# A change to a kernel

A Trainium2 kernel in raw Bass. Each change is traced through the code before it is run; then its result is given, and at the end why.

## The inputs

From the reference program:

~~~python
kernel_name = 'mk_adj_preln_d2_adj_r2_b007f1'
~~~

The reference program's inputs, by name, type and shape:

~~~text
x: float32 [64, 128, 128]
adj: float32 [128, 128]
L0_gnn_Wg0: float32 [128, 128]
L0_gnn_bg0: float32 [128]
L0_gnn_Wg1: float32 [128, 128]
L0_gnn_bg1: float32 [128]
L0_gnn_Wih: float32 [4, 512, 128]
L0_gnn_Whh: float32 [4, 512, 128]
L0_gnn_bih: float32 [4, 512]
L0_gnn_bhh: float32 [4, 512]
L1_gnn_W: float32 [3, 128, 128]
L1_gnn_bias: float32 [128]
~~~

## The kernel

This version passes the check below.

~~~python
from collections import namedtuple
from contextlib import ExitStack
import concourse.bass as bass
from concourse import mybir
F32 = mybir.dt.float32
F32R = mybir.dt.float32r
ALU = mybir.AluOpType
ACT = mybir.ActivationFunctionType
B, T, D = 64, 128, 128
G = 16
GROUPS = B // G
HB = G // 2
STREAMS = 2
PACK = 512 // T
QUARTERS = 4
HBANKS = HB // PACK
EPS = 1e-5
ADJ_PARTS = 3
I, F, C, O = range(4)
FIRST_STEP = (I, C, O)
LATER_STEP = (I, C, F, O)
F_READ = LATER_STEP.index(F) + 1
SKIPS = (1, 2, 3, 4)
def lstm_units():
    units = []
    for p in SKIPS:
        chunks = max(1, (T // p) * HB // 512)
        nw = (T // p) // chunks
        for c in range(chunks):
            for j in range(p):
                for s in range(STREAMS):
                    units.append((p, s, j, c * nw, nw, FIRST_STEP if j == 0 else LATER_STEP))
    return units
UNITS = lstm_units()
GATES_BEFORE = [sum(len(u[5]) for u in UNITS[:k]) for k in range(len(UNITS) + 1)]
GATES = GATES_BEFORE[-1]
STEPS_OF = [2 if u[5] == FIRST_STEP else 4 for u in UNITS]
STEPS_BEFORE = [sum(STEPS_OF[:k]) for k in range(len(UNITS) + 1)]
STEPS = STEPS_BEFORE[-1]
def last_unit(k, s):
    return next((n for n in range(k - 1, -1, -1) if UNITS[n][1] == s), None)
LAST_OF = [last_unit(len(UNITS), s) for s in range(STREAMS)]
ADJP, OUTP = "adj", "out"
Plan = namedtuple("Plan", [
    "at",
    "after_f",
    "chunks",
    "read_after",
    "read_ahead",
    "out_before",
])
def both(n):
    return (ADJP, n), (OUTP, n - 1)
START = {(1, 1): ((ADJP, 0),), (2, 0): both(1), (2, 1): both(2), (2, 2): both(3),
         (3, 0): both(4), (3, 1): both(5), (3, 2): both(6)}
STEADY = Plan(
    at={**START, (4, 0): both(7), (4, 1): both(8), (4, 2): both(9), (5, 0): both(10), (5, 1): ((OUTP, 10),),
        (7, 4): ((ADJP, 11),), (9, 0): both(12), (10, 1): ((OUTP, 12),),
        (13, 4): ((ADJP, 13),), (15, 0): both(14), (15, 2): both(15), (16, 1): ((OUTP, 15),)},
    after_f=(11, 13), chunks=((0, 3), (3, 3), (6, 3), (9, 2), (11, 2), (13, 3)),
    read_after={2: 0, 3: 1, 4: 2, 5: 3}, read_ahead={10: 4, 16: 5}, out_before={7: 4, 11: 5, 17: 6})
LATE = Plan(
    at={**START, (4, 0): ((OUTP, 6),), (7, 4): ((ADJP, 7),), (9, 0): both(8), (10, 1): ((OUTP, 8),),
        (13, 4): ((ADJP, 9),), (15, 0): both(10), (15, 2): both(11), (16, 1): ((OUTP, 11),)},
    after_f=(7, 9), chunks=((0, 3), (3, 3), (6, 1), (7, 2), (9, 3), (12, 4)),
    read_after={2: 0, 3: 1, 4: 2}, read_ahead={10: 3, 16: 4}, out_before={7: 3, 11: 4, 17: 5})
CHUNKS = len(STEADY.chunks)
TAIL = range(LATE.chunks[-1][0], G)
NORM_AT, SPLIT_AT = 0, 2
CELL_EARLY = (1, 2, 15)
def chunk_of(plan, n):
    c = next(c for c, (first, size) in enumerate(plan.chunks) if first <= n < first + size)
    return c, n == plan.chunks[c][0], n == sum(plan.chunks[c]) - 1
LN_STATS_AT = {4 + k: range(3 * k, min(3 * k + 3, G)) for k in range(6)}
LN_COMBINE_AT = 10
LN_APPLY_AT = {12 + k: (2 * k, 2 * k + 1) for k in range(G // 2)}
LN_RELU_AT = {15: 0, 19: 1}
def program(nc, x_tbd, adj_t, wg0, bg0_col, wg1, bg1, wih_t, whh_t, bih_t, bhh_t, w_l1, bias, out_tbd):
    with ExitStack() as ctx:
        def sb(name, shape, dt=F32):
            return ctx.enter_context(nc.sbuf_tensor(name, shape, dt))
        def sem(name):
            return ctx.enter_context(nc.semaphore(name))
        X = sb("X", [T, B, D])
        H0 = sb("H0", [T, G, D])
        H3 = sb("H3", [T, G, D])
        H3H = sb("H3H", [T, HB, D], F32R)
        H3L = sb("H3L", [T, HB, D], F32R)
        U = sb("U", [128, STREAMS, HB * T])
        Z = sb("Z", [128, STREAMS, HB * T])
        Y = sb("Y", [T, STREAMS, HB * D])
        UK = sb("UK", [128, 4, ADJ_PARTS * T])
        HH = sb("HH", [128, STREAMS, T, HB], F32R)
        HL = sb("HL", [128, STREAMS, T, HB], F32R)
        SH = sb("SH", [128, STREAMS, 512], F32R)
        SL = sb("SL", [128, STREAMS, 512], F32R)
        GT = sb("GT", [128, STREAMS, 4, 512])
        CS = sb("CS", [128, STREAMS, 512])
        IC = sb("IC", [128, STREAMS, 512])
        TC = sb("TC", [128, STREAMS, 512])
        HT = sb("HT", [128, STREAMS, 512])
        WI = sb("WI", [D, 4, 4 * D])
        WH = sb("WH", [D, 3, 4 * D])
        WIH = sb("WIH", [D, 4, 4 * D], F32R)
        WIL = sb("WIL", [D, 4, 4 * D], F32R)
        WHH = sb("WHH", [D, 3, 4 * D], F32R)
        WHL = sb("WHL", [D, 3, 4 * D], F32R)
        ADJ = sb("ADJ", [T, T])
        ADJ3 = sb("ADJ3", [T, ADJ_PARTS, T])
        ADJ3H = sb("ADJ3H", [T, ADJ_PARTS, T], F32R)
        ADJ3L = sb("ADJ3L", [T, ADJ_PARTS, T], F32R)
        WG0 = sb("WG0", [D, D])
        WG1 = sb("WG1", [D, D])
        WL1 = sb("WL1", [D, ADJ_PARTS, D])
        BG0 = sb("BG0", [D, 1])
        BG0T = sb("BG0T", [D, T])
        BG1 = sb("BG1", [T, D])
        BIAS = sb("BIAS", [T, D])
        BI = sb("BI", [D, 16])
        BH = sb("BH", [D, 16])
        BG = sb("BG", [D, 16])
        ONES = sb("ONES", [T, D])
        IDENT = sb("IDENT", [128, 128])
        IDENTR = sb("IDENTR", [128, 128], F32R)
        ST1 = sb("ST1", [T, G, 6])
        MINUS1 = sb("MINUS1", [T, G])
        SHIFT1 = sb("SHIFT1", [T, G])
        VE1 = sb("VE1", [T, G])
        RS1 = sb("RS1", [T, G])
        ST2 = sb("ST2", [T, G, 6])
        MINUS2 = sb("MINUS2", [T, G])
        SHIFT2 = sb("SHIFT2", [T, HB])
        LN = sb("LN", [T, 5, G])
        VE2 = sb("VE2", [T, G])
        RS2 = sb("RS2", [T, G])
        NHALF = sb("NHALF", [T, G])
        PS = ctx.enter_context(nc.psum_tensor("PS", [128, 8, 512], F32))
        x_quarter = [sem(f"x_quarter{q}") for q in range(QUARTERS)]
        x_rest = sem("x_rest")
        w_adj = sem("w_adj")
        w_gcn = sem("w_gcn")
        w_lstm = sem("w_lstm")
        w_late = sem("w_late")
        consts = sem("consts")
        split_w = sem("split_w")
        bias_ready = sem("bias_ready")
        rowsum_mm = sem("rowsum_mm")
        bn1 = sem("bn1")
        ln_step = sem("ln_step")
        var1 = sem("var1")
        rs1 = sem("rs1")
        shift1 = sem("shift1")
        norm1 = sem("norm1")
        h0_first = sem("h0_first")
        h0_ready = sem("h0_ready")
        u_mm = sem("u_mm")
        u_sb = sem("u_sb")
        z_mm = sem("z_mm")
        z_sb = sem("z_sb")
        h1_ready = sem("h1_ready")
        y_mm = sem("y_mm")
        y_sb = sem("y_sb")
        out_ready = sem("out_ready")
        v_mm = sem("v_mm")
        h_high = sem("h_high")
        h_low = sem("h_low")
        gate_mm = sem("gate_mm")
        gate_act = sem("gate_act")
        lstm_step = sem("lstm_step")
        cell_ready = sem("cell_ready")
        tanh_ready = sem("tanh_ready")
        h_out = sem("h_out")
        t_mm = sem("t_mm")
        x2_ready = sem("x2_ready")
        bn2 = sem("bn2")
        var2 = sem("var2")
        rs2 = sem("rs2")
        shift2 = sem("shift2")
        norm2 = sem("norm2")
        h3_first = sem("h3_first")
        h3_high = sem("h3_high")
        h3_second = sem("h3_second")
        xb_ready = sem("xb_ready")
        uk_mm = sem("uk_mm")
        uk_sb = sem("uk_sb")
        out_mm = sem("out_mm")
        stored = sem("stored")
        COMBINE = 5
        def bank(s, n):
            return PS[:, 4 * s + n, :]
        def as_batches(ap):
            return ap.rearrange("p (b t) -> p b t", b=PACK)
        def windows(h, s, p, j, w0, nw):
            first = p * w0 + j
            return h[:, s, first:first + p * (nw - 1) + 1:p, :]
        def wait_apart(eng, sem, count, met, met_count):
            count = count if isinstance(count, int) else eng.snap(count)
            eng.wait_ge(met, met_count)
            eng.wait_ge(sem, count)
        block = ctx.enter_context(nc.Block())
        @block.sync
        def _(sp):
            for q in range(QUARTERS):
                part = slice(q * G // QUARTERS, (q + 1) * G // QUARTERS)
                sp.dma_start(X[:, part, :], x_tbd[:, part, :]).then_inc(x_quarter[q], 16)
                if q == 0:
                    sp.dma_start(ADJ[:, :], adj_t).then_inc(w_adj, 16)
            sp.dma_start(WG0[:, :], wg0).then_inc(w_gcn, 16)
            sp.dma_start(BG0[:, :], bg0_col).then_inc(w_gcn, 16)
            sp.dma_start(WG1[:, :], wg1).then_inc(w_gcn, 16)
            sp.dma_start(BG1[:, :], bg1.rearrange("(a n) -> a n", a=1).broadcast_to([T, D])).then_inc(w_gcn, 16)
            sp.dma_start(BI[:, :], bih_t).then_inc(w_gcn, 16)
            sp.dma_start(BH[:, :], bhh_t).then_inc(w_gcn, 16)
            sp.dma_start(WI[:, :, :], wih_t).then_inc(w_lstm, 16)
            sp.dma_start(WH[:, :, :], whh_t).then_inc(w_lstm, 16)
            sp.dma_start(WL1[:, :, :], w_l1).then_inc(w_late, 16)
            sp.dma_start(BIAS[:, :], bias.rearrange("(a n) -> a n", a=1).broadcast_to([T, D])).then_inc(w_late, 16)
            for g in range(1, GROUPS):
                sp.dma_start(X[:, g * G:(g + 1) * G, :], x_tbd[:, g * G:(g + 1) * G, :]).then_inc(x_rest, 16)
            def store(i, plan):
                for c, (first, size) in enumerate(plan.chunks):
                    sp.wait_ge(out_ready, CHUNKS * i + c + 1)
                    part = bass.ds(i * G + first, size)
                    sp.dma_start(out_tbd[:, part, :], X[:, part, :]).then_inc(stored, 16)
            with sp.Fori(0, GROUPS - 2) as i:
                store(i, STEADY)
            store(GROUPS - 2, LATE)
            store(GROUPS - 1, STEADY)
            sp.wait_ge(stored, 16 * GROUPS * CHUNKS)
        @block.gpsimd
        def _(pool):
            pool.memset(ONES[:, :], 1.0).then_inc(consts, 1)
            pool.memset(NHALF[:, :], -0.5).then_inc(consts, 1)
            def rstd(ve, var, count, rs, done, lo, hi):
                pool.wait_ge(var, count)
                pool.tensor_tensor(rs[:, lo:hi], ve[:, lo:hi], NHALF[:, lo:hi], ALU.pow).then_inc(done, 1)
            pool.wait_ge(consts, 2)
            for q in range(QUARTERS):
                part = slice(q * G // QUARTERS, (q + 1) * G // QUARTERS)
                rstd(VE1, var1, 2 * q + 2, RS1, rs1, part.start, part.stop)
                pool.wait_ge(rs1, q + 1)
                pool.tensor_tensor(SHIFT1[:, part], MINUS1[:, part], RS1[:, part], ALU.mult).then_inc(shift1, 1)
            pool.wait_ge(w_lstm, 32)
            done = 0
            for p in range(4):
                pairs = [(WI[:, p, :], WIH[:, p, :], WIL[:, p, :])]
                if p:
                    pairs.append((WH[:, p - 1, :], WHH[:, p - 1, :], WHL[:, p - 1, :]))
                for w, high, low in pairs:
                    pool.tensor_copy(high, w).then_inc(split_w, 1)
                    done += 1
                    pool.wait_ge(split_w, done)
                    pool.tensor_tensor(low, w, high.bitcast(F32), ALU.subtract).then_inc(split_w, 1)
                    done += 1
            pool.memset(IDENT[:, :], 0.0).then_inc(consts, 1)
            pool.wait_ge(consts, 3)
            pool.affine_select(out=IDENT[:, :], in_=IDENT[:, :], compare_op=ALU.not_equal, fill=1.0,
                               base=0, pattern=[[-1, 128]], channel_multiplier=1).then_inc(consts, 1)
            pool.wait_ge(consts, 4)
            pool.tensor_copy(IDENTR[:, :], IDENT[:, :]).then_inc(consts, 1)
            pool.wait_ge(w_adj, 16)
            for k, (op, sign) in enumerate(((ALU.is_equal, 1), (ALU.is_gt, 1), (ALU.is_gt, -1))):
                pool.affine_select(out=ADJ3[:, k, :], in_=ADJ[:, :], compare_op=op, fill=0.0,
                                   base=0, pattern=[[-sign, T]], channel_multiplier=sign).then_inc(consts, 1)
            pool.wait_ge(consts, 8)
            pool.tensor_copy(ADJ3H[:, :, :], ADJ3[:, :, :]).then_inc(consts, 1)
            pool.wait_ge(consts, 9)
            pool.tensor_tensor(ADJ3L[:, :, :], ADJ3[:, :, :], ADJ3H[:, :, :].bitcast(F32),
                               ALU.subtract).then_inc(consts, 1)
            pool.wait_ge(w_late, 32)
            def group(i, more):
                if more:
                    rstd(VE1, var1, 2 * (QUARTERS + i + 1), RS1, rs1, 0, G)
                for s in range(STREAMS):
                    rstd(VE2, var2, 2 * STREAMS * i + 2 * s + 2, RS2, rs2, HB * s, HB * s + HB)
                    if s == 0:
                        pool.wait_ge(rs2, STREAMS * i + 1)
                        pool.tensor_tensor(SHIFT2[:, :], MINUS2[:, 0:HB], RS2[:, 0:HB], ALU.mult).then_inc(shift2, 1)
                for s in range(STREAMS):
                    if s == 0:
                        pool.wait_ge(h3_first, HB * i + HB)
                    else:
                        pool.wait_ge(norm2, HB * i + HB)
                    part = bass.ds(i * G + s * HB, HB)
                    pool.tensor_tensor(X[:, part, :], X[:, part, :],
                                       BIAS[:, :].unsqueeze(1).broadcast_to([T, HB, D]),
                                       ALU.add).then_inc(xb_ready, 1)
            with pool.Fori(0, GROUPS - 1) as i:
                group(i, True)
            group(GROUPS - 1, False)
        @block.tensor
        def _(pe):
            def graph_u(s, g):
                first = isinstance(g, int) and g == 0
                if not first:
                    pe.wait_ge(h0_ready, STREAMS * (g - 1) + s + 1)
                for n in range(HB):
                    if first:
                        pe.wait_ge(h0_first, HB * s + n + 1)
                    mm = pe.matmul(as_batches(bank(s, 2 + n // PACK))[:, n % PACK, :],
                                   H0[:, s * HB + n, :], ADJ[:, :], start=True, stop=True)
                    if n % PACK == PACK - 1:
                        mm.then_inc(u_mm, 1)
            def graph_z(s, g, after_transpose):
                for n in range(HBANKS):
                    pe.wait_ge(u_sb, 2 * HBANKS * g + s * HBANKS + n + 1)
                    if after_transpose:
                        pe.wait_ge(x2_ready, 2 * HBANKS * (g - 1) + s * HBANKS + n + 1)
                    pe.matmul(bank(s, n), WG0[:, :], U[:, s, 512 * n:512 * n + 512],
                              start=True, stop=True).then_inc(z_mm, 1)
            def graph_y(s, g):
                for n in range(HB):
                    if n % PACK == 0:
                        pe.wait_ge(h1_ready, 2 * HBANKS * g + s * HBANKS + n // PACK + 1)
                    mm = pe.matmul(as_batches(bank(s, 2 + n // PACK))[:, n % PACK, :],
                                   Z[:, s, T * n:T * n + T], WG1[:, :], start=True, stop=True)
                    if n % PACK == PACK - 1:
                        mm.then_inc(y_mm, 1)
            def graph_v(s, g):
                for n in range(HB):
                    if n % PACK == 0:
                        pe.wait_ge(y_sb, 2 * HBANKS * g + s * HBANKS + n // PACK + 1)
                    mm = pe.matmul(as_batches(bank(s, n // PACK))[:, n % PACK, :],
                                   Y[:, s, D * n:D * n + D], ADJ[:, :], start=True, stop=True)
                    if n % PACK == PACK - 1:
                        mm.then_inc(v_mm, 1)
            def unit(k, i, plan):
                p, s, j, w0, nw, gates = UNITS[k]
                prev = last_unit(k, s)
                n = nw * HB
                if prev is None:
                    pe.wait_ge(h_high, 2 * HBANKS * i + HBANKS * (s + 1))
                    pe.wait_ge(h_low, 2 * HBANKS * i + HBANKS * (s + 1))
                if s == 0 and j == 0 and w0 == 0 and isinstance(i, int) and i == 0:
                    pe.wait_ge(split_w, 4 * p - 2)
                if plan and k in plan.out_before:
                    pe.wait_ge(out_ready, CHUNKS * (i - 1) + plan.out_before[k])
                x_high, x_low = windows(HH, s, p, j, w0, nw), windows(HL, s, p, j, w0, nw)
                for m, q in enumerate(gates):
                    for what, b in plan.at.get((k, m), ()) if plan else ():
                        last_piece(what, b, i - 1, k, plan)
                    if j == 0 and p > 1 and m == 0:
                        pe.wait_ge(lstm_step, STEPS * i + STEPS_BEFORE[prev] + STEPS_OF[prev])
                    if prev is not None:
                        read = UNITS[prev][5].index(q) if q in UNITS[prev][5] else 0
                        pe.wait_ge(gate_act, GATES * i + GATES_BEFORE[prev] + read + 1)
                    dst = bank(s, q)[:, 0:n].rearrange("p (w b) -> p w b", b=HB)
                    cols = slice(q * D, q * D + D)
                    pe.matmul(dst, WIH[:, p - 1, cols], x_high, start=True, stop=False)
                    pe.matmul(dst, WIL[:, p - 1, cols], x_high, start=False, stop=False)
                    if j == 0 and p > 1 and m == 0:
                        pe.wait_ge(h_out, len(UNITS) * i + prev + 1)
                    mm = pe.matmul(dst, WIH[:, p - 1, cols], x_low, start=False, stop=(j == 0))
                    if j == 0:
                        mm.then_inc(gate_mm, 1)
                if j > 0:
                    pe.wait_ge(lstm_step, STEPS * i + STEPS_BEFORE[prev] + STEPS_OF[prev])
                    for q in gates:
                        dst = bank(s, q)[:, 0:n]
                        cols = slice(q * D, q * D + D)
                        pe.matmul(dst, WHH[:, p - 2, cols], SH[:, s, 0:n], start=False, stop=False)
                        pe.matmul(dst, WHL[:, p - 2, cols], SH[:, s, 0:n], start=False, stop=False)
                        if q == gates[0]:
                            pe.wait_ge(h_out, len(UNITS) * i + prev + 1)
                        pe.matmul(dst, WHH[:, p - 2, cols], SL[:, s, 0:n], start=False,
                                  stop=True).then_inc(gate_mm, 1)
                for what, b in plan.at.get((k, len(gates)), ()) if plan else ():
                    last_piece(what, b, i - 1, k, plan)
            def transpose_h(s, i):
                pe.wait_ge(lstm_step, STEPS * i + STEPS_BEFORE[LAST_OF[s] + 1])
                for n in range(HB):
                    dst = as_batches(bank(s, n // PACK))[:, n % PACK, :]
                    pe.matmul(dst, HH[:, s, :, n], IDENTR[:, :], start=True, stop=False)
                    if n == 0:
                        pe.wait_ge(h_out, len(UNITS) * i + LAST_OF[s] + 1)
                    mm = pe.matmul(dst, HL[:, s, :, n], IDENTR[:, :], start=False, stop=True)
                    if n % PACK == PACK - 1:
                        mm.then_inc(t_mm, 1)
            def last_uk(g, n, ps):
                if n < HB:
                    pe.wait_ge(h3_first, HB * g + n + 1)
                elif n == HB:
                    pe.wait_ge(h3_second, g + 1)
                dst = ps[:, 0:ADJ_PARTS * T]
                adj, adj_high, adj_low = (a[:, :, :].rearrange("p k t -> p (k t)") for a in (ADJ3, ADJ3H, ADJ3L))
                if n < HB:
                    pe.matmul(dst, H3[:, n, :], adj, start=True, stop=True).then_inc(uk_mm, 1)
                else:
                    pe.matmul(dst, H3H[:, n - HB, :], adj_high, start=True, stop=False)
                    pe.matmul(dst, H3H[:, n - HB, :], adj_low, start=False, stop=False)
                    pe.matmul(dst, H3L[:, n - HB, :], adj_high, start=False, stop=True).then_inc(uk_mm, 1)
            def last_out(g, n, ps, plan):
                c, first, last = chunk_of(plan, n)
                pe.wait_ge(uk_sb, G * g + n + 1)
                for k in range(ADJ_PARTS):
                    mm = pe.matmul(as_batches(ps)[:, n - plan.chunks[c][0], :], UK[:, n % 4, k * T:(k + 1) * T],
                                   WL1[:, k, :], start=(k == 0), stop=(k == ADJ_PARTS - 1))
                if last:
                    mm.then_inc(out_mm, 1)
            def last_piece(what, n, g, k, plan):
                c, first, last = chunk_of(plan, n)
                if what == ADJP:
                    if n in plan.after_f:
                        pe.wait_ge(gate_act, GATES * g + GATES + GATES_BEFORE[last_unit(k, 0)] + F_READ)
                    elif n:
                        pe.wait_ge(uk_sb, G * g + n)
                    last_uk(g, n, bank(0, F))
                else:
                    if n in plan.after_f:
                        pe.wait_ge(gate_act, GATES * g + GATES + GATES_BEFORE[last_unit(k, 1)] + F_READ)
                    elif first and n:
                        pe.wait_ge(out_ready, CHUNKS * g + c)
                    last_out(g, n, bank(1, F), plan)
            pe.wait_ge(w_adj, 16)
            graph_u(0, 0)
            pe.wait_ge(consts, 2)
            pe.matmul(bank(0, 0)[:, 0:T], ONES[:, :], ADJ[:, :], start=True, stop=True).then_inc(rowsum_mm, 1)
            graph_u(1, 0)
            pe.wait_ge(bias_ready, 2)
            pe.wait_ge(w_gcn, 6 * 16)
            for s in range(STREAMS):
                graph_z(s, 0, False)
            for s in range(STREAMS):
                graph_y(s, 0)
            for s in range(STREAMS):
                graph_v(s, 0)
            def units(i, plan):
                for k in range(len(UNITS)):
                    unit(k, i, plan)
            def next_graph(i):
                pe.wait_ge(gate_act, GATES * i + GATES_BEFORE[LAST_OF[0]] + len(LATER_STEP))
                graph_u(0, i + 1)
                transpose_h(0, i)
                pe.wait_ge(gate_act, GATES * i + GATES)
                graph_u(1, i + 1)
                transpose_h(1, i)
                graph_z(0, i + 1, True)
                graph_z(1, i + 1, True)
                for s in range(STREAMS):
                    graph_y(s, i + 1)
                for s in range(STREAMS):
                    graph_v(s, i + 1)
            units(0, None)
            pe.wait_ge(consts, 10)
            pe.wait_ge(w_late, 32)
            next_graph(0)
            with pe.Fori(1, GROUPS - 1) as i:
                units(i, STEADY)
                next_graph(i)
            i = GROUPS - 1
            units(i, LATE)
            ring = [bank(0, 2), bank(0, 3), bank(1, 2), bank(1, 3)]
            pe.wait_ge(gate_act, GATES * i + GATES_BEFORE[LAST_OF[0]] + len(LATER_STEP))
            last_uk(i - 1, TAIL[0], ring[0])
            transpose_h(0, i)
            last_uk(i - 1, TAIL[1], ring[1])
            pe.wait_ge(gate_act, GATES * i + GATES)
            last_uk(i - 1, TAIL[2], ring[2])
            last_out(i - 1, TAIL[0], ring[3], LATE)
            transpose_h(1, i)
            last_uk(i - 1, TAIL[3], ring[0])
            for n in TAIL[1:]:
                last_out(i - 1, n, ring[3], LATE)
            out_ring = [bank(0, 0), bank(0, 1), bank(1, 0), bank(1, 1)]
            lag = 2
            for n in range(G + lag):
                if n == 3:
                    pe.wait_ge(out_ready, CHUNKS * i)
                if n < G:
                    last_uk(i, n, ring[n % 4])
                if n >= lag:
                    c, first, last = chunk_of(STEADY, n - lag)
                    if first and c >= 4:
                        pe.wait_ge(out_ready, CHUNKS * i + c - 3)
                    last_out(i, n - lag, out_ring[c % 4], STEADY)
        @block.scalar
        def _(act):
            def relu_h0(s, g):
                act.wait_ge(norm1, G * (g - 1) + HB * (s + 1))
                part = H0[:, s * HB:(s + 1) * HB, :]
                act.activation(part, part, ACT.Relu).then_inc(h0_ready, 1)
            def copy_u(s, g):
                for n in range(HBANKS):
                    act.wait_ge(u_mm, 2 * HBANKS * g + s * HBANKS + n + 1)
                    act.activation(U[:, s, 512 * n:512 * n + 512], bank(s, 2 + n), ACT.Copy).then_inc(u_sb, 1)
            def relu_z(s, g):
                for n in range(HBANKS):
                    act.wait_ge(z_sb, 2 * HBANKS * g + s * HBANKS + n + 1)
                    part = Z[:, s, 512 * n:512 * n + 512]
                    act.activation(part, part, ACT.Relu).then_inc(h1_ready, 1)
            def high_h(s, g):
                for n in range(HBANKS):
                    act.wait_ge(v_mm, 2 * HBANKS * g + s * HBANKS + n + 1)
                    act.activation(HH[:, s, :, n * PACK:(n + 1) * PACK].rearrange("p t b -> p b t"),
                                   as_batches(bank(s, n)), ACT.Relu).then_inc(h_high, 1)
            def norm_relu_h3(i, batches):
                act.wait_ge(shift2, i + 1)
                for b in batches:
                    act.activation(H3[:, b, :], X[:, i * G + b, :], ACT.Relu,
                                   bias=SHIFT2[:, b:b + 1], scale=RS2[:, b:b + 1]).then_inc(h3_first, 1)
            def copy_uk(g, n, ps):
                act.wait_ge(uk_mm, G * g + n + 1)
                act.activation(UK[:, n % 4, :], ps[:, 0:ADJ_PARTS * T], ACT.Copy).then_inc(uk_sb, 1)
            act.wait_ge(consts, 2)
            act.activation(TC[:, 0, 0:G], NHALF[:, :], ACT.Sigmoid)
            for b in range(G):
                if b % (G // QUARTERS) == 0:
                    act.wait_ge(shift1, b // (G // QUARTERS) + 1)
                act.activation(H0[:, b, :], X[:, b, :], ACT.Relu, bias=SHIFT1[:, b:b + 1],
                               scale=RS1[:, b:b + 1]).then_inc(h0_first, 1)
            copy_u(0, 0)
            copy_u(1, 0)
            for part in (relu_z, high_h):
                part(0, 0)
                part(1, 0)
            act.wait_ge(bias_ready, 1)
            def unit(k, i, plan):
                p, s, j, w0, nw, gates = UNITS[k]
                prev = last_unit(k, s)
                n = nw * HB
                if p == 1 and prev is not None:
                    act.wait_ge(lstm_step, STEPS * i + STEPS_BEFORE[prev] + STEPS_OF[prev] - 1)
                for m, q in enumerate(gates):
                    for what, b in plan.at.get((k, m), ()) if plan else ():
                        if what == ADJP:
                            copy_uk(i - 1, b, bank(0, F))
                    act.wait_ge(gate_mm, GATES * i + GATES_BEFORE[k] + m + 1)
                    act.activation(GT[:, s, q, 0:n], bank(s, q)[:, 0:n],
                                   ACT.Tanh if q == C else ACT.Sigmoid,
                                   bias=BG[:, 4 * (p - 1) + q:4 * (p - 1) + q + 1]).then_inc(gate_act, 1)
                for what, b in plan.at.get((k, len(gates)), ()) if plan else ():
                    if what == ADJP:
                        copy_uk(i - 1, b, bank(0, F))
                if plan is LATE and k == len(UNITS) - 1:
                    copy_uk(i - 1, TAIL[0], bank(0, 2))
                act.wait_ge(cell_ready, len(UNITS) * i + k + 1)
                act.activation(TC[:, s, 0:n], CS[:, s, 0:n], ACT.Tanh).then_inc(tanh_ready, 1)
            def units(i, more, plan):
                for k in range(len(UNITS)):
                    unit(k, i, plan)
                    if more and k in LN_RELU_AT:
                        relu_h0(LN_RELU_AT[k], i + 1)
            def next_graph(i):
                for part in (copy_u, relu_z):
                    part(0, i + 1)
                    part(1, i + 1)
                norm_relu_h3(i, range(HB))
                high_h(0, i + 1)
                high_h(1, i + 1)
            units(0, True, None)
            next_graph(0)
            with act.Fori(1, GROUPS - 1) as i:
                units(i, True, STEADY)
                next_graph(i)
            i = GROUPS - 1
            units(i, False, LATE)
            ring = [bank(0, 2), bank(0, 3), bank(1, 2), bank(1, 3)]
            for n in TAIL[1:]:
                copy_uk(i - 1, n, ring[(n - TAIL[0]) % 3])
            ahead = 3
            norm_relu_h3(i, range(ahead))
            for n in range(G):
                if n + ahead < HB:
                    norm_relu_h3(i, [n + ahead])
                copy_uk(i, n, ring[n % 4])
        @block.vector
        def _(dve):
            def stats1(g, batches):
                for b in batches:
                    dve.bn_stats(ST1[:, b, :], X[:, g * G + b, :]).then_inc(bn1, 1)
            def combine(st, done, count, before, minus, ve, var, lo, hi):
                diff, total, spread, square, both = (LN[:, n, lo:hi] for n in range(5))
                dve.wait_ge(done, count)
                dve.tensor_tensor(diff, st[:, lo:hi, 1], st[:, lo:hi, 4], ALU.subtract).then_inc(ln_step, 1)
                dve.tensor_tensor(total, st[:, lo:hi, 1], st[:, lo:hi, 4], ALU.add).then_inc(ln_step, 1)
                dve.tensor_tensor(spread, st[:, lo:hi, 2], st[:, lo:hi, 5], ALU.add).then_inc(ln_step, 1)
                dve.wait_ge(ln_step, before + 1)
                dve.tensor_tensor(square, diff, diff, ALU.mult).then_inc(ln_step, 1)
                dve.wait_ge(ln_step, before + 2)
                dve.tensor_scalar(minus[:, lo:hi], total, -0.5, None, ALU.mult).then_inc(var, 1)
                dve.wait_ge(ln_step, before + 4)
                dve.scalar_tensor_tensor(out=both, in0=square, scalar=D / 4, in1=spread,
                                         op0=ALU.mult, op1=ALU.add).then_inc(ln_step, 1)
                dve.wait_ge(ln_step, before + 5)
                dve.tensor_scalar(ve[:, lo:hi], both, 1 / D, EPS, ALU.mult, ALU.add).then_inc(var, 1)
            def norm_h0(g, ready, batches):
                dve.wait_ge(rs1, ready)
                for b in batches:
                    dve.tensor_scalar(H0[:, b, :], X[:, g * G + b, :], MINUS1[:, b:b + 1], RS1[:, b:b + 1],
                                      ALU.add, ALU.mult).then_inc(norm1, 1)
            def bias_z(s, g):
                for n in range(HBANKS):
                    dve.wait_ge(z_mm, 2 * HBANKS * g + s * HBANKS + n + 1)
                    dve.tensor_tensor(as_batches(Z[:, s, 512 * n:512 * n + 512]), as_batches(bank(s, n)),
                                      BG0T[:, :].unsqueeze(1).broadcast_to([128, PACK, T]),
                                      ALU.add).then_inc(z_sb, 1)
            def bias_y(s, g):
                for n in range(HBANKS):
                    dve.wait_ge(y_mm, 2 * HBANKS * g + s * HBANKS + n + 1)
                    dve.tensor_tensor(as_batches(Y[:, s, 512 * n:512 * n + 512]), as_batches(bank(s, 2 + n)),
                                      BG1[:, :].unsqueeze(1).broadcast_to([128, PACK, D]),
                                      ALU.add).then_inc(y_sb, 1)
            def low_h(s, g):
                for n in range(HBANKS):
                    dve.wait_ge(h_high, 2 * HBANKS * g + s * HBANKS + n + 1)
                    part = slice(n * PACK, (n + 1) * PACK)
                    dve.scalar_tensor_tensor(out=HL[:, s, :, part].rearrange("p t b -> p b t"),
                                             in0=as_batches(bank(s, n)), scalar=0.0,
                                             in1=HH[:, s, :, part].rearrange("p t b -> p b t").bitcast(F32),
                                             op0=ALU.max, op1=ALU.subtract).then_inc(h_low, 1)
            def unit_cell(k, i):
                p, s, j, w0, nw, gates = UNITS[k]
                n = nw * HB
                done = GATES * i + GATES_BEFORE[k]
                steps = STEPS * i + STEPS_BEFORE[k]
                dve.wait_ge(gate_act, done + 2)
                if j == 0:
                    dve.tensor_tensor(CS[:, s, 0:n], GT[:, s, I, 0:n], GT[:, s, C, 0:n],
                                      ALU.mult).then_inc(cell_ready, 1)
                    return
                dve.tensor_tensor(IC[:, s, 0:n], GT[:, s, I, 0:n], GT[:, s, C, 0:n],
                                  ALU.mult).then_inc(lstm_step, 1)
                dve.wait_ge(gate_act, done + 3)
                dve.tensor_tensor(CS[:, s, 0:n], GT[:, s, F, 0:n], CS[:, s, 0:n],
                                  ALU.mult).then_inc(lstm_step, 1)
                dve.wait_ge(lstm_step, steps + 2)
                dve.tensor_tensor(CS[:, s, 0:n], IC[:, s, 0:n], CS[:, s, 0:n],
                                  ALU.add).then_inc(cell_ready, 1)
            def hidden_parts(k):
                p, s, j, w0, nw, gates = UNITS[k]
                n = nw * HB
                if j == p - 1:
                    return (windows(HH, s, p, j, w0, nw), windows(HL, s, p, j, w0, nw),
                            HT[:, s, 0:n].rearrange("p (w b) -> p w b", b=HB))
                return SH[:, s, 0:n], SL[:, s, 0:n], HT[:, s, 0:n]
            def unit_hidden(k, i):
                p, s, j, w0, nw, gates = UNITS[k]
                n = nw * HB
                steps = STEPS * i + STEPS_BEFORE[k] + STEPS_OF[k]
                high, low, full = hidden_parts(k)
                dve.wait_ge(tanh_ready, len(UNITS) * i + k + 1)
                dve.tensor_tensor(HT[:, s, 0:n], GT[:, s, O, 0:n], TC[:, s, 0:n],
                                  ALU.mult).then_inc(lstm_step, 1)
                dve.wait_ge(lstm_step, steps - 1)
                dve.tensor_copy(high, full).then_inc(lstm_step, 1)
            def unit_low(k, i):
                high, low, full = hidden_parts(k)
                dve.wait_ge(lstm_step, STEPS * i + STEPS_BEFORE[k] + STEPS_OF[k])
                dve.tensor_tensor(low, full, high.bitcast(F32), ALU.subtract).then_inc(h_out, 1)
            def add_x(s, i):
                for n in range(HBANKS):
                    dve.wait_ge(t_mm, 2 * HBANKS * i + s * HBANKS + n + 1)
                    part = bass.ds(i * G + s * HB + n * PACK, PACK)
                    dve.tensor_tensor(X[:, part, :], as_batches(bank(s, n)), X[:, part, :],
                                      ALU.add).then_inc(x2_ready, 1)
            def stats2(s, i):
                wait_apart(dve, x2_ready, 2 * HBANKS * i + HBANKS * (s + 1), x_quarter[0], 16)
                for b in range(s * HB, s * HB + HB):
                    dve.bn_stats(ST2[:, b, :], X[:, i * G + b, :]).then_inc(bn2, 1)
            def combine2(s, i, more):
                combine(ST2, bn2, G * i + HB * (s + 1), COMBINE * (QUARTERS + 3 * i + s + (1 if more else 0)),
                        MINUS2, VE2, var2, s * HB, s * HB + HB)
            def norm_h3(i):
                dve.wait_ge(rs2, STREAMS * i + 2)
                for b in range(HB, G):
                    dve.tensor_scalar(H3[:, b, :], X[:, i * G + b, :], MINUS2[:, b:b + 1], RS2[:, b:b + 1],
                                      ALU.add, ALU.mult).then_inc(norm2, 1)
            def split_h3(i):
                wait_apart(dve, norm2, HB * i + HB, x_quarter[0], 16)
                dve.tensor_scalar(H3H[:, :, :], H3[:, HB:G, :], 0.0, None, ALU.max).then_inc(h3_high, 1)
                wait_apart(dve, h3_high, i + 1, x_quarter[0], 16)
                dve.scalar_tensor_tensor(out=H3L[:, :, :], in0=H3[:, HB:G, :], scalar=0.0,
                                         in1=H3H[:, :, :].bitcast(F32),
                                         op0=ALU.max, op1=ALU.subtract).then_inc(h3_second, 1)
            def add_out(g, c, ps, plan):
                first, size = plan.chunks[c]
                dve.wait_ge(out_mm, CHUNKS * g + c + 1)
                dve.wait_ge(xb_ready, STREAMS * g + (first + size - 1) // HB + 1)
                part = bass.ds(g * G + first, size)
                dve.tensor_tensor(X[:, part, :], as_batches(ps)[:, 0:size, :], X[:, part, :],
                                  ALU.add).then_inc(out_ready, 1)
            for q in range(QUARTERS):
                lo, hi = q * G // QUARTERS, (q + 1) * G // QUARTERS
                dve.wait_ge(x_quarter[q], 16)
                stats1(0, range(lo, hi))
                combine(ST1, bn1, hi, COMBINE * q, MINUS1, VE1, var1, lo, hi)
            dve.wait_ge(w_gcn, 6 * 16)
            dve.tensor_tensor(BG[:, :], BI[:, :], BH[:, :], ALU.add).then_inc(bias_ready, 1)
            dve.wait_ge(rowsum_mm, 1)
            dve.tensor_scalar(BG0T[:, :], bank(0, 0)[:, 0:T], BG0[:, 0:1], None, ALU.mult).then_inc(bias_ready, 1)
            dve.wait_ge(bias_ready, 2)
            for part in (bias_z, bias_y, low_h):
                part(0, 0)
                part(1, 0)
            dve.wait_ge(x_rest, 16 * (GROUPS - 1))
            def units(i, more, plan):
                for k in range(len(UNITS)):
                    if plan and k in plan.read_ahead:
                        add_out(i - 1, plan.read_ahead[k], bank(1, F), plan)
                    if k not in CELL_EARLY:
                        unit_cell(k, i)
                    if plan and k in plan.read_after:
                        add_out(i - 1, plan.read_after[k], bank(1, F), plan)
                    if more and k in LN_STATS_AT:
                        stats1(i + 1, LN_STATS_AT[k])
                    if more and k == LN_COMBINE_AT:
                        combine(ST1, bn1, G * i + 2 * G, COMBINE * (QUARTERS + 3 * i),
                                MINUS1, VE1, var1, 0, G)
                    if more and k in LN_APPLY_AT:
                        norm_h0(i + 1, QUARTERS + i + 1, LN_APPLY_AT[k])
                    unit_hidden(k, i)
                    if k + 1 in CELL_EARLY:
                        unit_cell(k + 1, i)
                    unit_low(k, i)
                    if plan and k == NORM_AT:
                        norm_h3(i - 1)
                    if plan and k == SPLIT_AT:
                        split_h3(i - 1)
            def next_graph(i):
                add_x(0, i)
                stats2(0, i)
                add_x(1, i)
                bias_z(0, i + 1)
                combine2(0, i, True)
                bias_z(1, i + 1)
                bias_y(0, i + 1)
                bias_y(1, i + 1)
                stats2(1, i)
                low_h(0, i + 1)
                combine2(1, i, True)
                low_h(1, i + 1)
            units(0, True, None)
            next_graph(0)
            with dve.Fori(1, GROUPS - 1) as i:
                units(i, True, STEADY)
                next_graph(i)
            i = GROUPS - 1
            units(i, False, LATE)
            add_x(0, i)
            stats2(0, i)
            combine2(0, i, False)
            add_x(1, i)
            stats2(1, i)
            combine2(1, i, False)
            add_out(i - 1, CHUNKS - 1, bank(1, 3), LATE)
            norm_h3(i)
            split_h3(i)
            out_ring = [bank(0, 0), bank(0, 1), bank(1, 0), bank(1, 1)]
            for c in range(CHUNKS):
                add_out(i, c, out_ring[c % 4], STEADY)
def kernel(**inputs):
    import numpy as np
    import concourse.bacc as bacc
    from concourse import mybir as _mybir
    from concourse.bass_utils import run_bass_kernel_spmd
    a = {k: np.asarray(v) for k, v in inputs.items()}
    def gates_t(w):
        return w.transpose(2, 0, 1)
    laid_out = {
        "x_tbd": a["x"].transpose(1, 0, 2),
        "adj_t": a["adj"].T,
        "wg0": a["L0_gnn_Wg0"],
        "bg0_col": a["L0_gnn_bg0"].reshape(D, 1),
        "wg1": a["L0_gnn_Wg1"],
        "bg1": a["L0_gnn_bg1"],
        "wih_t": gates_t(a["L0_gnn_Wih"]),
        "whh_t": gates_t(a["L0_gnn_Whh"][1:]),
        "bih_t": a["L0_gnn_bih"].reshape(16, D).T,
        "bhh_t": a["L0_gnn_bhh"].reshape(16, D).T,
        "w_l1": a["L1_gnn_W"].transpose(1, 0, 2),
        "bias": a["L1_gnn_bias"],
    }
    nc = bacc.Bacc("TRN2", target_bir_lowering=False, num_devices=1)
    arrays, args = {}, []
    for name, v in laid_out.items():
        v = np.ascontiguousarray(v)
        arrays[name] = v
        args.append(nc.dram_tensor(name, v.shape, _mybir.dt.from_np(v.dtype), kind="ExternalInput").ap())
    args.append(nc.dram_tensor("out_tbd", (T, B, D), _mybir.dt.float32, kind="ExternalOutput").ap())
    program(nc, *args)
    r = run_bass_kernel_spmd(nc, [arrays], core_ids=[0])
    return np.ascontiguousarray(r.results[0]["out_tbd"].transpose(1, 0, 2))
~~~

## The check

Each version is built for the chip and then run in the instruction-level simulator with its race detector on. The run must end, and the outputs must be finite and agree with the reference within bounds. A version can fail by a data race, a semaphore race, a deadlock, NaN or inf, wrong values, a read of memory that it has not written, or a refusal by the build. The simulator fills memory that was never written with NaN and refuses most reads of bytes that still belong to an earlier tile.

## Change 1, to the kernel above

~~~diff
--- before.py
+++ after.py
@@ -114,6 +114,8 @@
         WL1 = sb("WL1", [D, ADJ_PARTS, D])
         BG0 = sb("BG0", [D, 1])
         BG0T = sb("BG0T", [D, T])
+        FLOOR0 = sb("FLOOR0", [D, T])
+        YBIAS = sb("YBIAS", [T, D])
         BG1 = sb("BG1", [T, D])
         BIAS = sb("BIAS", [T, D])
         BI = sb("BI", [D, 16])
@@ -145,6 +147,7 @@
         split_w = sem("split_w")
         bias_ready = sem("bias_ready")
         rowsum_mm = sem("rowsum_mm")
+        ybias_mm = sem("ybias_mm")
         bn1 = sem("bn1")
         ln_step = sem("ln_step")
         var1 = sem("var1")
@@ -157,7 +160,6 @@
         u_sb = sem("u_sb")
         z_mm = sem("z_mm")
         z_sb = sem("z_sb")
-        h1_ready = sem("h1_ready")
         y_mm = sem("y_mm")
         y_sb = sem("y_sb")
         out_ready = sem("out_ready")
@@ -311,7 +313,7 @@
             def graph_y(s, g):
                 for n in range(HB):
                     if n % PACK == 0:
-                        pe.wait_ge(h1_ready, 2 * HBANKS * g + s * HBANKS + n // PACK + 1)
+                        pe.wait_ge(z_sb, 2 * HBANKS * g + s * HBANKS + n // PACK + 1)
                     mm = pe.matmul(as_batches(bank(s, 2 + n // PACK))[:, n % PACK, :],
                                    Z[:, s, T * n:T * n + T], WG1[:, :], start=True, stop=True)
                     if n % PACK == PACK - 1:
@@ -418,8 +420,11 @@
             graph_u(1, 0)
             pe.wait_ge(bias_ready, 2)
             pe.wait_ge(w_gcn, 6 * 16)
-            for s in range(STREAMS):
-                graph_z(s, 0, False)
+            pe.matmul(bank(1, 0)[:, 0:D], BG0T[:, :], WG1[:, :], start=True, stop=True).then_inc(ybias_mm, 1)
+            pe.wait_ge(bias_ready, 3)
+            graph_z(0, 0, False)
+            pe.wait_ge(bias_ready, 4)
+            graph_z(1, 0, False)
             for s in range(STREAMS):
                 graph_y(s, 0)
             for s in range(STREAMS):
@@ -483,11 +488,6 @@
                 for n in range(HBANKS):
                     act.wait_ge(u_mm, 2 * HBANKS * g + s * HBANKS + n + 1)
                     act.activation(U[:, s, 512 * n:512 * n + 512], bank(s, 2 + n), ACT.Copy).then_inc(u_sb, 1)
-            def relu_z(s, g):
-                for n in range(HBANKS):
-                    act.wait_ge(z_sb, 2 * HBANKS * g + s * HBANKS + n + 1)
-                    part = Z[:, s, 512 * n:512 * n + 512]
-                    act.activation(part, part, ACT.Relu).then_inc(h1_ready, 1)
             def high_h(s, g):
                 for n in range(HBANKS):
                     act.wait_ge(v_mm, 2 * HBANKS * g + s * HBANKS + n + 1)
@@ -510,9 +510,8 @@
                                scale=RS1[:, b:b + 1]).then_inc(h0_first, 1)
             copy_u(0, 0)
             copy_u(1, 0)
-            for part in (relu_z, high_h):
-                part(0, 0)
-                part(1, 0)
+            high_h(0, 0)
+            high_h(1, 0)
             act.wait_ge(bias_ready, 1)
             def unit(k, i, plan):
                 p, s, j, w0, nw, gates = UNITS[k]
@@ -541,9 +540,8 @@
                     if more and k in LN_RELU_AT:
                         relu_h0(LN_RELU_AT[k], i + 1)
             def next_graph(i):
-                for part in (copy_u, relu_z):
-                    part(0, i + 1)
-                    part(1, i + 1)
+                copy_u(0, i + 1)
+                copy_u(1, i + 1)
                 norm_relu_h3(i, range(HB))
                 high_h(0, i + 1)
                 high_h(1, i + 1)
@@ -592,13 +590,13 @@
                 for n in range(HBANKS):
                     dve.wait_ge(z_mm, 2 * HBANKS * g + s * HBANKS + n + 1)
                     dve.tensor_tensor(as_batches(Z[:, s, 512 * n:512 * n + 512]), as_batches(bank(s, n)),
-                                      BG0T[:, :].unsqueeze(1).broadcast_to([128, PACK, T]),
-                                      ALU.add).then_inc(z_sb, 1)
+                                      FLOOR0[:, :].unsqueeze(1).broadcast_to([128, PACK, T]),
+                                      ALU.max).then_inc(z_sb, 1)
             def bias_y(s, g):
                 for n in range(HBANKS):
                     dve.wait_ge(y_mm, 2 * HBANKS * g + s * HBANKS + n + 1)
                     dve.tensor_tensor(as_batches(Y[:, s, 512 * n:512 * n + 512]), as_batches(bank(s, 2 + n)),
-                                      BG1[:, :].unsqueeze(1).broadcast_to([128, PACK, D]),
+                                      YBIAS[:, :].unsqueeze(1).broadcast_to([128, PACK, D]),
                                       ALU.add).then_inc(y_sb, 1)
             def low_h(s, g):
                 for n in range(HBANKS):
@@ -688,7 +686,11 @@
             dve.tensor_tensor(BG[:, :], BI[:, :], BH[:, :], ALU.add).then_inc(bias_ready, 1)
             dve.wait_ge(rowsum_mm, 1)
             dve.tensor_scalar(BG0T[:, :], bank(0, 0)[:, 0:T], BG0[:, 0:1], None, ALU.mult).then_inc(bias_ready, 1)
-            dve.wait_ge(bias_ready, 2)
+            dve.tensor_scalar(FLOOR0[:, :], bank(0, 0)[:, 0:T], BG0[:, 0:1], -1.0,
+                              ALU.mult, ALU.mult).then_inc(bias_ready, 1)
+            dve.wait_ge(ybias_mm, 1)
+            dve.tensor_tensor(YBIAS[:, :], bank(1, 0)[:, 0:D], BG1[:, :], ALU.add).then_inc(bias_ready, 1)
+            dve.wait_ge(bias_ready, 4)
             for part in (bias_z, bias_y, low_h):
                 part(0, 0)
                 part(1, 0)
~~~

### Trace

1. Hunks in order.
- New SBUF tensors FLOOR0 [D, T] and YBIAS [T, D].
- New semaphore `ybias_mm`; `h1_ready` removed.
- `graph_y` waits on `z_sb` instead of `h1_ready`.
- PE prologue: new matmul BG0T × WG1 into bank(1, 0), then waits `bias_ready` 3 and 4 before the two `graph_z` calls.
- ACT: `relu_z` removed, with its calls in the prologue and in `next_graph`.
- DVE: `bias_z` is a max with FLOOR0; `bias_y` adds YBIAS.
- DVE prologue: FLOOR0 from bank(0, 0), a wait on `ybias_mm`, YBIAS from bank(1, 0), and a final wait of 4.

2. Algebra. Let B = BG0T = rowsum[t]·bg0[d]. The old Z was relu(z + B), and the old Y was ZᵀWG1 + BG1. The new Z is max(z, −B), and relu(z + B) = max(z, −B) + B. So Y needs the extra term BᵀWG1. The added matmul has stationary BG0T [D, T] and moving WG1 [D, D]. It gives BG0Tᵀ·WG1 of shape [T, D], the layout of BG1 and Y. `YBIAS = bank(1, 0)[:, 0:D] + BG1` holds the whole constant. FLOOR0 multiplies by BG0 and then by −1.0, an exact negation of B. The sum is only regrouped in fp32, which costs rounding in proportion to |B|.

3. Do shape and batch alignment match? `as_batches` views 512 columns as 4 batches of T columns. FLOOR0 is broadcast over the batch dimension as BG0T was. YBIAS is broadcast over four batches of D columns, with t on partitions, as BG1 was. Both match.

4. Legality. FLOOR0's instruction has one PSUM tensor, an SBUF [128, 1] fp32 pointer scalar and an immediate. The Trainium skill's page on DVE scalar operands allows pointer scalars and says an immediate is fp32 whatever the other scalar is. YBIAS and the max each take one PSUM and one SBUF tensor, so the limit of one PSUM tensor input holds. The new matmul is fp32 on both sides with 128 output columns, 512 bytes inside one 2 KiB bank, with start=True.

5. Values of `bias_ready`. Every increment is on DVE, in program order: BG 1, BG0T 2, FLOOR0 3, YBIAS 4. DVE is a strict FIFO. ACT waits 1 (BG), and PE waits 2, 3 and 4. Each threshold names one prefix of a single engine's stream, so no different increment can meet it.

6. Does the new matmul read finished bytes? BG0T is covered by `pe.wait_ge(bias_ready, 2)`. WG1 is covered by `pe.wait_ge(w_gcn, 6 * 16)`, the full count of all six DMAs. Its destination is bank(1, 0), physical bank 4. Earlier PE writes went to banks 2 and 3 (`graph_u(0, 0)`), 0 (rowsum) and 6 and 7 (`graph_u(1, 0)`). ACT's `copy_u` reads banks 2, 3, 6 and 7. Nothing else touches bank 4.

7. Could `graph_z(0, 0)` overwrite bank 0 while DVE still reads the row sums? BG0T and FLOOR0 both read bank(0, 0). PE writes it only after `bias_ready` 3, FLOOR0's completion. DVE may meanwhile read bank 4 for YBIAS while PE writes banks 0 and 1, which are different banks. `graph_z(1, 0)` writes banks 4 and 5 only after `bias_ready` 4, when YBIAS has finished. The two waits close both collisions.

8. Does DVE see FLOOR0 and YBIAS? Both are written and read on DVE, and the skill says same-engine read-after-write needs a semaphore. `dve.wait_ge(bias_ready, 4)` stands before the first `bias_z` and `bias_y`. YBIAS's own read of bank 4 follows `ybias_mm` 1. BG1 is covered by `w_gcn` 96.

9. Can the prologue lock? DVE stops at `ybias_mm`. PE must pass `graph_u(0, 0)`, rowsum and `graph_u(1, 0)`, which need `h0_first` up to 16. ACT makes those from `shift1` 1..4, pool from `var1` up to 8, and DVE issued all of these before its wait. PE then needs `bias_ready` 2, already issued. `graph_z(0, 0)` needs `u_sb` 1 and 2, from `copy_u`, and `bias_ready` 3, issued before the DVE wait. No cycle.

10. `graph_y` counts, with HBANKS = 2: the threshold is 4g + 2s + n//4 + 1. For g=0 they are 1, 2 (s=0) and 3, 4 (s=1). `bias_z(0, 0)` increments to 1, 2 and `bias_z(1, 0)` to 3, 4. For g=2 they are 9..12, and `bias_z(0, 2)` starts from 8. For g=3, the last, they are 13..16. The order of the two calls in DVE's `next_graph` is unchanged. Each threshold means that Z half-block is written.

11. Waits lost with `relu_z`. Z is now written only by DVE. The overwrite in group g follows `z_mm` of g, while PE's reads of Z in g−1 precede `y_mm` of g−1, on which DVE's `bias_y` already waited. `graph_v` writes banks (s, 0..1), which `bias_z` reads. PE has waited on `z_sb` in `graph_y` before that, then on `y_sb`. `graph_y` writes banks (s, 2..3), last read by `copy_u`, and `graph_z` waited on both `u_sb` counts of that stream.

12. ACT now reaches `norm_relu_h3(i)` without passing `z_sb`. Does anything it writes lose protection? H3[:, 0:8] was last read by `last_uk(i − 1, n)` for n < 8. ACT waited on `uk_mm` for each of those in its `copy_uk` calls during the units. X and SHIFT2 are covered by `shift2` i+1, through pool, `var2`, `bn2` and `x2_ready`. Pool's bias add to X then waits on `h3_first`, after all eight ACT reads.

13. `high_h(0, i + 1)` overwrites HH, which PE's `transpose_h` and DVE's `unit_low` read. It waits on `v_mm`, whose matmuls waited on `y_sb` from DVE, issued after those reads. PE's transposes precede `graph_v` in order, and MATMULs complete in program order. U is overwritten by `copy_u` after `u_mm`; its previous readers precede the `v_mm` that ACT waited on in the last `high_h`. These edges did not run through `relu_z`.

14. Steady-state cycle? ACT at `shift2` i+1 needs DVE `combine2(0, i)`, which follows `bias_z(0, i + 1)`. That needs `z_mm`, which needs `u_sb`, issued by ACT earlier, and `x2_ready` from `add_x(0, i)`, which comes earlier on DVE. PE's `graph_y` then needs only DVE. The chain advances. In the last group there is no next graph, and its code is untouched.

15. Space. The large tensors total about 199,168 bytes per partition and the small ones 1,828, near 200,996. Adding 1,024 gives 202,020, against about 212,992 usable. The semaphore count is unchanged, and no use of `h1_ready` or `relu_z` remains.

16. Weighing. No fault was found. The riskiest new access is the bank(1, 0) scratch, shared by the new matmul, the YBIAS read and `graph_z(1, 0)`. It is closed by `pe.wait_ge(bias_ready, 4)` and `dve.wait_ge(ybias_mm, 1)`. What remains is slight doubt over the mixed pointer and immediate operand and over rounding. The forecast is that this version should pass.

Verdict before the run: it passes the check (chance of passing: 94 in 100).

### Result

The version passed the check. It also gave the right result on a Trainium2 chip.

## Why change 1 passed

A near version failed with a data race:

~~~text
PsumBankConflict: PSUM bank conflict (core 0): PE WRITE(PS) and the earlier DVE READ(PS) both use PSUM bank 0, partitions 0-31, and nothing orders them: the earlier instruction is DVE instruction #47 and engine PE is only synchronized with DVE instructions through #46.
Prior Instruction I-4033 : DVE TensorScalarPtr out=[dt.float32@FLOOR0_set:[[128, 128], [1, 128]]] in=[dt.float32@PS_set:[[4096, 128], [1, 128]], dt.float32@BG0_set:[[1, 128], [1, 1]], -1] op0=AluOpType.mult reverse0=False op1=AluOpType.mult reverse1=False apply_transpose=False is_tensor_scalar_addr=False is_scalar_tensor_tensor=False is_tensor_tensor_scan=False negate_second_output=False  update:S[bias_ready]++1
[cut]
~~~

From that version to this one:

~~~diff
--- before.py
+++ after.py
@@ -422,4 +422,5 @@
             pe.wait_ge(w_gcn, 6 * 16)
             pe.matmul(bank(1, 0)[:, 0:D], BG0T[:, :], WG1[:, :], start=True, stop=True).then_inc(ybias_mm, 1)
+            pe.wait_ge(bias_ready, 3)
             graph_z(0, 0, False)
             pe.wait_ge(bias_ready, 4)
~~~

The change adds a second DVE read of the row sums in `bank(0, 0)`: the FLOOR0 instruction, the third increment of `bias_ready`. The old `pe.wait_ge(bias_ready, 2)` covers only BG and BG0T. The next PE write to that bank is the first matmul of `graph_z(0, 0, False)`. `pe.wait_ge(bias_ready, 3)` now stands before it, so FLOOR0's read has completed. The new matmul in between writes only `bank(1, 0)`.

The near version lacks exactly that line. Its message names the DVE instruction writing FLOOR0 as the earlier read of bank 0, and says PE is synchronized only through DVE #46, likely the BG0T instruction at count 2. The message is cut here before any PE instruction is shown; `graph_z(0, 0, False)` is likely, since the missing wait stood directly before it. Its `u_sb` wait follows ACT copies and orders nothing after FLOOR0. The PSUM page's rule is to guard by bank × quadrant with semaphores; overlapping accesses by two engines raise `PSUM_COLLISION`.

The other scratch, `bank(1, 0)`, is read for YBIAS before increment 4, and `pe.wait_ge(bias_ready, 4)` stands before `graph_z(1, 0, False)`. The values hold because relu(z + B) = max(z, −B) + B, and YBIAS restores BᵀWG1.

The trace in hindsight. The forecast was right. Step 7 decided it: it asked whether `graph_z(0, 0)` could overwrite bank 0 during the FLOOR0 read and closed that with count 3, the very line the near version lacks. Its closing step ranks `bank(1, 0)` as riskiest, while the near run broke on bank 0; step 7 had covered both. The recount of step 10 gives thresholds 1 to 4 for g=0, 9 to 12 for g=2 and 13 to 16 for g=3. Step 15 recounts to 199,168 + 1,828 + 1,024 = 202,020 bytes. The result settles both open doubts, the mixed pointer and immediate operand and the rounding, in the simulator and on the chip for these inputs.

To carry over. When a change adds another read of a PSUM bank on one engine, check that the wait before the next TensorE write to that bank counts the new last reader, and is not still set to the old one.
